# A change to a kernel

A Trainium2 kernel in raw Bass. Each change is traced through the code before it is run; then its result is given, and at the end why.

## The inputs

From the reference program:

~~~python
kernel_name = 'mk_recurrent_d1_jaxref_r8_88a42d'
~~~

The reference program's inputs, by name, type and shape:

~~~text
L0_attn_hidden_states: float32 [8, 512, 256]
L0_attn_Wq: float32 [256, 32, 64]
L0_attn_bq: float32 [32, 64]
L0_attn_Wk: float32 [256, 8, 64]
L0_attn_bk: float32 [8, 64]
L0_attn_Wv: float32 [256, 8, 64]
L0_attn_bv: float32 [8, 64]
L0_attn_Wo: float32 [32, 64, 256]
L0_attn_bo: float32 [256]
L0_attn_sinks: float32 [32]
L0_ffn_weight: float32 [256, 256]
L0_ffn_weight_scale: float32 []
L0_ffn_bias: float32 [256]
~~~

## The kernel

This version passes the check below. Parts that the changes do not touch are left out, as marked.

~~~python
from contextlib import ExitStack
import numpy as np
import concourse.bass as bass
import concourse.mybir as mybir
F32 = mybir.dt.float32
F32R = mybir.dt.float32r
BF16 = mybir.dt.bfloat16
U32 = mybir.dt.uint32
ALU = mybir.AluOpType
ACT = mybir.ActivationFunctionType
AX = mybir.AxisListType
P = 128
BATCH, SEQ, M = 8, 512, 256
HEADS, KV, D = 32, 8, 64
GROUP = HEADS // KV
TILES = SEQ // P
KT = M // P
HALF = D // 2
QUAD = P // HALF
QUADS = KV // QUAD
STEPS = BATCH * KV
NR = GROUP
DV = D + 1
V_SLOTS = KV + 1
W_K, W_V, W_Q = 0, QUADS * 2 * P, QUADS * 2 * P + KV * D
W_ALL = W_Q + KV * 2 * P
WINDOW = 128
WAVELENGTH = 150000.0
SCALE = D ** -0.25
LN_EPS = 1e-5
FP8_MAX, SCALE_EPS = 448.0, 1e-7
MASKED = -1e30
LOWEST = -3e38
EXPONENT_BITS = 0x7F800000
FP8_MIN_NORMAL = 2.0 ** -6
ROUND_TO_4_BITS = 1.5 * 2.0 ** 20
NP = 6
SIGMOID_LOWEST = -87.0
W_CHUNKS, O_CHUNKS = 3 * KT, 4
N_CHUNKS = W_CHUNKS + O_CHUNKS + 1
FFN_CHUNK = W_CHUNKS + 1
ROWS = (BATCH - 1) * TILES
FIRST_CHUNKS = 2 * KT
Q_IN = 16 * 2
K_HIGH_IN = 16 * 4
K_LOW_IN = 16 * 2
BLOCKS = [[k for k in (t - 1, t + 1, t) if 0 <= k < TILES] for t in range(TILES)]
FIRST = [sum(len(b) for b in BLOCKS[:t]) for t in range(TILES + 1)]
CUT = [sum(len(b) - 1 for b in BLOCKS[:t]) for t in range(TILES + 1)]
NB, NCUT = FIRST[-1], CUT[-1]
def upto(eng, sem, count):
    if count > 0:
        eng.wait_ge(sem, count)
def stand_apart(eng, passed):
    eng.sem_inc(passed, 1)
def back(step, q, n):
    return (step, q - n) if q >= n else (step - 1, q - n + TILES)
def real(step):
    return 0 <= step < STEPS
def window(q):
    k0 = max(q - 1, 0)
    return k0, (min(q + 1, TILES - 1) - k0 + 1) * P
# ... lines 63 to 76 left out
def heads_at(it, q):
    return (0, 2, 1, 3) if it >= 0 and q == 0 or it >= 0 and chunk_at(it // KV, it % KV, q) is not None else (0, 1, 2, 3)
def gated_window_attention(nc, x, w_all, b_q, b_k, b_v, w_o, b_o, sinks, w_ffn, w_scale, b_ffn, rope_cos, rope_sin,
# ... lines 80 to 83 left out
    with ExitStack() as ctx:
        def sb(name, shape, dt):
            return ctx.enter_context(nc.sbuf_tensor(name, shape, dt))
# ... lines 87 to 100 left out
        scale_w = sb("scale_w", [P, 1], F32)
        ident = sb("ident", [P, P], F32)
        ident_r = sb("ident_r", [P, P], F32R)
        ident_b = sb("ident_b", [P, P], BF16)
        ones = sb("ones", [1, P], F32)
# ... lines 106 to 112 left out
        gate = sb("gate", [P, TILES, M], F32)
        ffn_e = sb("ffn_e", [P, 2, M], F32)
        stats = sb("stats", [P, TILES, 6], F32)
        moments = sb("moments", [P, TILES, 2], F32)
        var_eps = sb("var_eps", [P, TILES], F32)
        rstd = sb("rstd", [P, TILES], F32)
        x_moments = sb("x_moments", [P, ROWS, 2], F32)
        x_var = sb("x_var", [P, ROWS], F32)
        x_rstd = sb("x_rstd", [P, ROWS], F32)
        x_ends = sb("x_ends", [P, 2 * ROWS + 1], F32)
        eps_all = sb("eps_all", [P, ROWS], F32)
        minus_half_all = sb("minus_half_all", [P, ROWS], F32)
        amax = sb("amax", [P, 1], F32)
        scale_row = sb("scale_row", [1, 4], F32)
        inv_scale = sb("inv_scale", [P, 1], F32)
        q_even = sb("q_even", [P, SEQ], F32)
        q_odd = sb("q_odd", [P, SEQ], F32)
        q_first = sb("q_first", [P, SEQ], F32)
        q_second = sb("q_second", [P, SEQ], F32)
        q_first_hi = sb("q_first_hi", [P, SEQ], F32)
        q_second_hi = sb("q_second_hi", [P, SEQ], F32)
        k_first = sb("k_first", [P, SEQ], F32)
        k_second = sb("k_second", [P, SEQ], F32)
        k_first_hi = sb("k_first_hi", [P, SEQ], F32)
        k_second_hi = sb("k_second_hi", [P, SEQ], F32)
        qT_full = sb("qT_full", [P, 2, GROUP, SEQ], F32R)
        qT_high = sb("qT_high", [P, 2, GROUP, SEQ], F32R)
        kT_high = sb("kT_high", [P, 3, SEQ], F32R)
        kT_low = sb("kT_low", [P, 3, SEQ], F32R)
        v = sb("v", [P, V_SLOTS, TILES, DV], F32)
        neg_parts = sb("neg_parts", [P, 2, 2, NR], F32R)
        junk = sb("junk", [P, 2, 3 * P], BF16)
        row_max = sb("row_max", [P, 2, 2, GROUP], F32)
        sink_exp = sb("sink_exp", [P, 2, TILES, GROUP], F32)
        prob_all = sb("prob_all", [P, NP * GROUP * P], F32)
        prob = prob_all[:, :].rearrange("p (s n) -> p s n", s=NP)
        den = sb("den", [P, GROUP], F32)
        rden = sb("rden", [P, GROUP], F32)
        o_norm = sb("o_norm", [P, GROUP, D], F32)
        oT_hi = sb("oT_hi", [P, 2, KT * P], F32R)
        oT_lo = sb("oT_lo", [P, 2, KT * P], F32R)
        def bank(name):
            return ctx.enter_context(nc.psum_tensor(name, [P, 512], F32))
        ring = [bank(f"ring{i}") for i in range(3)]
        score = [bank(f"score{i}") for i in range(2)]
        pv_bank = bank("pv_bank")
        acc = [bank(f"acc{i}") for i in range(2)]
        pv = pv_bank[:, 0:GROUP * DV].rearrange("p (h d) -> p h d", h=GROUP)
        def sem(name):
            return ctx.enter_context(nc.semaphore(name))
        s_const_in = sem("const_in")
        s_id_memset = sem("id_memset")
        s_id_ready = sem("id_ready")
        s_ones_ready = sem("ones_ready")
        s_w_hi_done = sem("w_hi_done")
        s_w_lo_done = sem("w_lo_done")
        s_late_lo_done = sem("late_lo_done")
        s_w_scaled = sem("w_scaled")
        s_x_got = sem("x_got")
        s_row_bn = sem("row_bn")
        s_row_stat = sem("row_stat")
# ... lines 174 to 226 left out
        s_v_done = sem("v_done")
        s_max_turned_pe = sem("max_turned_pe")
        s_max_rows_done = sem("max_rows_done")
        s_max_pe = sem("max_pe")
        s_max_done = sem("max_done")
# ... lines 232 to 241 left out
        s_oT_lo_done = sem("oT_lo_done")
# ... lines 243 to 262 left out
        def raw(n):
            return spare[chunk_at_first[n]]
        def first_x(m):
            return spare[x_at_first[m - 1]].rearrange("p (t m) -> p t m", m=M)
        @block.sync
        def _(sp):
            def load_first_x(m):
                sp.dma_start(first_x(m), x_rows[m]).then_inc(first_x_in[m - 1], 16)
            def load_chunk(n):
                sp.dma_start(raw(n), chunks[n][0]).then_inc(chunk_in[n], 16)
            def keys_high_in(t):
                quad, r = t // QUAD, slice(t % QUAD, P, QUAD)
                sp.wait_ge(s_k_hi, 2 * quad + 2)
                upto(sp, s_score_pe, NB * (t - 2))
                upto(sp, s_kT_high_in, K_HIGH_IN * t)
                for row, part in ((0, k_first_hi), (HALF, k_second_hi), (D, k_first_hi), (D + HALF, k_second_hi)):
                    sp.dma_start(kT_high[row:row + HALF, t % 3, :].bitcast(F32), part[r, :]).then_inc(s_kT_high_in, 16)
            def keys_low_in(t):
                quad, r = t // QUAD, slice(t % QUAD, P, QUAD)
                sp.wait_ge(s_k_lo, 2 * quad + 2)
                upto(sp, s_score_pe, NB * (t - 2))
                upto(sp, s_kT_low_in, K_LOW_IN * t)
                for row, part in ((0, k_first), (HALF, k_second)):
                    sp.dma_start(kT_low[row:row + HALF, t % 3, :].bitcast(F32), part[r, :]).then_inc(s_kT_low_in, 16)
            def queries_in(a, second):
                row, low, high, ready, done = (HALF, q_second, q_second_hi, s_second_lo, s_qT_second_in) if second else \
                    (0, q_first, q_first_hi, s_first_lo, s_qT_first_in)
                upto(sp, s_score_pe, NB * (a - 1))
                sp.wait_ge(ready, a + 1)
                upto(sp, done, Q_IN * a)
                sp.dma_start(qT_full[row:row + HALF, a % 2, :, :].bitcast(F32), low[:, :]).then_inc(done, 16)
                sp.dma_start(qT_full[D + row:D + row + HALF, a % 2, :, :].bitcast(F32), high[:, :]).then_inc(done, 16)
            def highs_in(b):
                sp.wait_ge(s_qT_first_in, Q_IN * (b + 1))
                sp.wait_ge(s_qT_second_in, Q_IN * (b + 1))
                upto(sp, s_qT_high_in, 16 * b)
                sp.dma_start(qT_high[0:D, b % 2, :, :].bitcast(F32), qT_full[D:2 * D, b % 2, :, :].bitcast(F32)) \
                    .then_inc(s_qT_high_in, 16)
            def result(n, j):
                sp.wait_ge(s_fin_done, n * 2 + j + 1)
                sp.dma_start(out_t[n][:, 2 * j:2 * j + 2, :], x_res[:, 2 * j:2 * j + 2, :]).then_inc(s_out_put, 16)
            def step(it):
# ... lines 305 to 316 left out
                if real(a):
                    queries_in(a, False)
                    queries_in(a, True)
                if real(t) and k == 6:
                    keys_low_in(t)
# ... lines 322 to 357 left out
            queries_in(0, False)
            queries_in(0, True)
            sp.wait_ge(s_row_done, 2)
            load_first_x(7)
# ... lines 362 to 373 left out
        def _(pool):
            nc.gpsimd.memset(ident[:, :], 0.0).then_inc(s_id_memset, 1)
            nc.gpsimd.memset(mask[:, :], 0.0).then_inc(s_id_memset, 1)
            nc.gpsimd.memset(eps_all[:, :], LN_EPS).then_inc(s_id_memset, 1)
# ... lines 378 to 380 left out
            pool.wait_ge(s_id_memset, 5)
            nc.gpsimd.affine_select(out=ident[:, :], in_=ident[:, :], compare_op=ALU.not_equal, fill=1.0, base=0,
                                    pattern=[[-1, P]], channel_multiplier=1).then_inc(s_id_ready, 1)
            nc.gpsimd.affine_select(out=mask[:, 0:P], in_=mask[:, 0:P], compare_op=ALU.is_ge, fill=MASKED, base=0,
# ... lines 385 to 387 left out
            def rstd_of(i):
                pool.wait_ge(s_ln_stat, i + 1)
                nc.gpsimd.tensor_tensor(var_eps[:, :], moments[:, :, 1], eps_all[:, 0:TILES], ALU.add).then_inc(s_ln_eps, 1)
                pool.wait_ge(s_ln_eps, i + 1)
                nc.gpsimd.tensor_tensor(rstd[:, :], var_eps[:, :], minus_half_all[:, 0:TILES], ALU.pow).then_inc(s_ln_rstd, 1)
            def rows_rstd(first, last):
                pool.wait_ge(s_row_stat, last)
                i = slice((first - 1) * TILES, last * TILES)
                nc.gpsimd.tensor_tensor(x_var[:, i], x_moments[:, i, 1], eps_all[:, i], ALU.add).then_inc(s_row_eps, 1)
                pool.wait_ge(s_row_eps, 2 if first > 1 else 1)
                nc.gpsimd.tensor_tensor(x_rstd[:, i], x_var[:, i], minus_half_all[:, i], ALU.pow) \
                    .then_inc(s_row_rstd, 1)
            def chunk_low(n):
                pool.wait_ge(s_w_hi_done, n + 1)
                _, hi, lo = chunks[n]
                nc.gpsimd.tensor_tensor(lo, raw(n), hi.bitcast(F32), ALU.subtract).then_inc(s_late_lo_done, 1)
            def turn_even(a):
                pool.wait_ge(s_even_done, a + 1)
                upto(pool, s_qT_first_in, Q_IN * a)
                upto(pool, s_qT_second_in, Q_IN * a)
                nc.gpsimd.tensor_tensor(q_first[:, :], q_even[:, :], cos[:, :], ALU.mult).then_inc(s_rope, 1)
                nc.gpsimd.tensor_tensor(q_second[:, :], q_even[:, :], sin[:, :], ALU.mult).then_inc(s_rope, 1)
            def turn_odd(a):
                pool.wait_ge(s_odd_done, a + 1)
                nc.gpsimd.tensor_tensor(q_second_hi[:, :], q_odd[:, :], sin[:, :], ALU.mult).then_inc(s_rope, 1)
                pool.wait_ge(s_rope, 6 * a + 3)
                nc.gpsimd.tensor_tensor(q_first[:, :], q_first[:, :], q_second_hi[:, :], ALU.subtract) \
                    .then_inc(s_rope, 1)
            def turn_rest(a):
                nc.gpsimd.tensor_tensor(q_odd[:, :], q_odd[:, :], cos[:, :], ALU.mult).then_inc(s_rope, 1)
                pool.wait_ge(s_rope, 6 * a + 5)
                nc.gpsimd.tensor_tensor(q_second[:, :], q_second[:, :], q_odd[:, :], ALU.add).then_inc(s_rope, 1)
            def first_low(a):
                pool.wait_ge(s_first_hi, a + 1)
                nc.gpsimd.tensor_tensor(q_first[:, :], q_first[:, :], q_first_hi[:, :], ALU.subtract) \
                    .then_inc(s_first_lo, 1)
            def second_low(a):
                pool.wait_ge(s_second_hi, a + 1)
                nc.gpsimd.tensor_tensor(q_second[:, :], q_second[:, :], q_second_hi[:, :], ALU.subtract) \
                    .then_inc(s_second_lo, 1)
            def keys_sum(quad):
                pool.wait_ge(s_k_turned, 4 * quad + 4)
                nc.gpsimd.tensor_tensor(k_first[:, :], k_first[:, :], k_first_hi[:, :], ALU.subtract) \
                    .then_inc(s_k_summed, 1)
                nc.gpsimd.tensor_tensor(k_second[:, :], k_second[:, :], k_second_hi[:, :], ALU.add) \
                    .then_inc(s_k_summed, 1)
            def keys_low(quad):
                pool.wait_ge(s_k_hi, 2 * quad + 2)
                nc.gpsimd.tensor_tensor(k_first[:, :], k_first[:, :], k_first_hi[:, :], ALU.subtract) \
                    .then_inc(s_k_lo, 1)
                nc.gpsimd.tensor_tensor(k_second[:, :], k_second[:, :], k_second_hi[:, :], ALU.subtract) \
                    .then_inc(s_k_lo, 1)
            def finish(n, j):
                pool.wait_ge(s_gated, n * 2 + j + 1)
                pool.wait_ge(s_res_got, 16 * n + 16)
                nc.gpsimd.tensor_tensor(x_res[:, 2 * j:2 * j + 2, :], x_res[:, 2 * j:2 * j + 2, :],
                                        gate[:, 2 * j:2 * j + 2, :], ALU.add).then_inc(s_fin_done, 1)
            def cut(c, q):
                for n, k in enumerate(BLOCKS[q]):
                    if k == q:
                        continue
                    pool.wait_ge(s_exp_done, NB * c + FIRST[q] + n + 1)
                    sign = 1 if k > q else -1
                    pr = prob[:, q % 2 * 3 + n, :].rearrange("p (h n) -> p h n", h=GROUP)
                    stand_apart(pool, s_pool_passed)
                    nc.gpsimd.affine_select(out=pr, in_=pr, compare_op=ALU.is_ge, fill=0.0, base=0,
                                            pattern=[[0, GROUP], [sign, P]], channel_multiplier=-sign) \
                        .then_inc(s_cut_done, 1)
            def step(it):
# ... lines 457 to 505 left out
        def _(act):
            def chunk_high(n):
                act.wait_ge(chunk_in[n], 16)
                if n == FFN_CHUNK:
                    act.wait_ge(s_const_in, 16 * len(consts))
                    nc.scalar.activation(raw(n), raw(n), ACT.Copy, scale=scale_w[:, 0:1]).then_inc(s_w_scaled, 1)
                    act.wait_ge(s_w_scaled, 1)
                nc.scalar.activation(chunks[n][1], raw(n), ACT.Copy).then_inc(s_w_hi_done, 1)
            act.wait_ge(s_id_ready, 3)
            nc.scalar.activation(ident_b[:, :], ident[:, :], ACT.Copy).then_inc(s_id_ready, 1)
            nc.scalar.activation(ident_r[:, :], ident[:, :], ACT.Copy).then_inc(s_id_ready, 1)
            def x_high(m, k):
                act.wait_ge(s_xT_pe, m * KT + k + 1)
                nc.scalar.activation(xT_hi[:, k, :], ring[2 - k][:, :], ACT.Copy).then_inc(s_xT_hi_done, 1)
            def xq_turned(m, k):
                act.wait_ge(s_xqT_pe, m * KT + k + 1)
                nc.scalar.activation(xqT[:, k, :], ring[2 - k][:, :], ACT.Copy).then_inc(s_xqT_done, 1)
            def scale_x(m):
                act.wait_ge(s_inv_ready, 1)
                act.wait_ge(s_xn_done, m + 1)
                act.wait_ge(s_xT_pe, m * KT + KT)
                nc.scalar.activation(x_in[:, :, :], x_in[:, :, :], ACT.Copy, scale=inv_scale[:, 0:1]) \
                    .then_inc(s_x_scaled, 1)
            def ffn_exp(n, j):
                act.wait_ge(s_ffn_clamped, n * 2 + j + 1)
                nc.scalar.activation(ffn_e[:, :, :], ffn_e[:, :, :], ACT.Exp, scale=-1.0) \
                    .then_inc(s_ffn_exp, 1)
            def exps(c, q, n):
                act.wait_ge(s_score_pe, NB * c + FIRST[q] + n + 1)
                nc.scalar.activation(prob[:, q % 2 * 3 + n, :], score[(FIRST[q] + n) % 2][:, :], ACT.Exp) \
                    .then_inc(s_exp_done, 1)
            def even_out(a):
                act.wait_ge(s_q_pe, 2 * a + 1)
                upto(act, s_rope, 6 * (a - 1) + 2)
                nc.scalar.activation(q_even[:, :], ring[1][:, :], ACT.Identity,
                                     bias=q_bias[:, a % KV * 2:a % KV * 2 + 1]).then_inc(s_even_done, 1)
            def odd_out(a):
                act.wait_ge(s_q_pe, 2 * a + 2)
                upto(act, s_rope, 6 * a)
                nc.scalar.activation(q_odd[:, :], ring[1 if a else 0][:, :], ACT.Identity,
                                     bias=q_bias[:, a % KV * 2 + 1:a % KV * 2 + 2]).then_inc(s_odd_done, 1)
            def first_high(a):
                act.wait_ge(s_rope, 6 * a + 4)
                nc.scalar.activation(q_first_hi[:, :].bitcast(F32R), q_first[:, :], ACT.Copy).then_inc(s_first_hi, 1)
            def second_high(a):
                act.wait_ge(s_rope, 6 * a + 6)
                nc.scalar.activation(q_second_hi[:, :].bitcast(F32R), q_second[:, :], ACT.Copy) \
                    .then_inc(s_second_hi, 1)
            def keys_first_high(quad):
                act.wait_ge(s_k_summed, 2 * quad + 2)
                nc.scalar.activation(k_first_hi[:, :].bitcast(F32R), k_first[:, :], ACT.Copy).then_inc(s_k_hi, 1)
            def keys_second_high(quad):
                nc.scalar.activation(k_second_hi[:, :].bitcast(F32R), k_second[:, :], ACT.Copy).then_inc(s_k_hi, 1)
            def max_rows(s, pair):
                act.wait_ge(s_max_turned_pe, 2 * s + pair + 1)
                for h in range(GROUP):
                    last = nc.scalar.activation(qT_high[D:D + NR, s % 2, h, pair * 2 * P:(pair + 1) * 2 * P],
                                                ring[2][0:NR, 0:2 * P], ACT.Copy, scale=ident[0:NR, h:h + 1])
                last.then_inc(s_max_rows_done, 1)
            def sinks_out(s, pair):
                act.wait_ge(s_neg_done, 2 * s + pair + 1)
                for h in range(GROUP):
                    col = s % KV * GROUP + h
                    last = nc.scalar.activation(sink_exp[:, s % 2, 2 * pair:2 * pair + 2, h],
                                                neg_parts[:, pair, :, h].bitcast(F32), ACT.Exp,
                                                bias=sink[:, col:col + 1])
                last.then_inc(s_sink_done, 1)
            def negated(s, pair):
                act.wait_ge(s_max_done, TILES * GROUP * s + 2 * GROUP * (pair + 1))
                upto(act, s_max_turned_pe, 2 * s + pair - 1)
                nc.scalar.activation(neg_parts[:, pair, :, :], row_max[:, pair, :, :], ACT.Copy, scale=-1.0) \
                    .then_inc(s_neg_done, 1)
            def o_high(c, q):
                act.wait_ge(s_oT_pe, TILES * c + q + 1)
                nc.scalar.activation(oT_hi[:, q % 2, :], ring[2][:, 0:KT * P], ACT.Copy).then_inc(s_oT_hi_done, 1)
            def step(it):
                n, k = it // KV, it % KV
                a, b = it + 2, it + 1
                quad = 2 * n + 1 + k // 4
                for q in range(TILES):
                    other = chunk_at(n, k, q)
                    if it == 0 and q == 0:
                        scale_x(0)
                        act.wait_ge(s_late_lo_done, W_CHUNKS - FIRST_CHUNKS)
                        act.wait_ge(s_row_done, BATCH - 1)
                    if q == 0 and real(a):
                        even_out(a)
                    if real(it):
                        exps(it, q, 0)
                        exps(it, q, 1)
                    if q == 0 and real(a):
                        odd_out(a)
                    if q == 1 and real(it):
                        max_rows(it, 1)
                    if q == 3 and real(b):
                        max_rows(b, 0)
                    if q == 3 and it >= 0 and real(a):
                        second_high(a)
                    if other is not None and other[0] == "x":
                        x_high(other[1], 0)
                        x_high(other[1], 1)
# ... lines 607 to 651 left out
        def _(dve):
            def statistics(buf, tiles):
                for t in tiles:
                    nc.vector.bn_stats(stats[:, t, :], buf[:, t, :]).then_inc(s_ln_bn, 1)
            def moments_of(i):
                upto(dve, s_xn_done, i)
                for t in range(TILES):
                    dve.wait_ge(s_ln_bn, TILES * i + t + 1)
                    stand_apart(dve, s_dve_passed)
                    last = nc.vector.bn_aggr(moments[:, t, :], stats[:, t, :])
                last.then_inc(s_ln_stat, 1)
            def normalise(i, buf, tiles):
                dve.wait_ge(s_ln_rstd, i + 1)
                for t in tiles:
                    last = nc.vector.tensor_scalar(buf[:, t, :], buf[:, t, :], moments[:, t, 0:1], rstd[:, t:t + 1],
                                                   ALU.subtract, ALU.mult)
                if TILES - 1 in tiles:
                    last.then_inc(s_xn_done, 1)
# ... lines 670 to 686 left out
            def widest():
                nc.vector.tensor_reduce(x_ends[:, 2 * ROWS:], x_in[:, :, :], AX.XY, ALU.max,
                                        apply_absolute_value=True).then_inc(s_row_self, 1)
                dve.wait_ge(s_row_rstd, 2)
                dve.wait_ge(s_row_done, BATCH - 1)
# ... lines 692 to 697 left out
                dve.wait_ge(s_row_self, 3)
                nc.vector.tensor_reduce(amax[:, :], x_ends[:, :], AX.X, ALU.max, apply_absolute_value=True) \
                    .then_inc(s_amax_done, 1)
            def chunk_low(n):
                dve.wait_ge(s_w_hi_done, n + 1)
                _, hi, lo = chunks[n]
                nc.vector.tensor_tensor(lo, raw(n), hi.bitcast(F32), ALU.subtract).then_inc(s_w_lo_done, 1)
            def exponents(m, j):
                dve.wait_ge(s_x_scaled, m + 1)
                if j:
                    dve.wait_ge(s_xq_done, 2 * m + 1)
                val, big = x_in[:, 2 * j:2 * j + 2, :], ffn_e[:, :, :]
                nc.vector.tensor_scalar(big.bitcast(U32), val.bitcast(U32), EXPONENT_BITS, None,
                                        ALU.bitwise_and).then_inc(s_quant_self, 1)
                dve.wait_ge(s_quant_self, 6 * m + 3 * j + 1)
                nc.vector.tensor_scalar(big, big, FP8_MIN_NORMAL, ROUND_TO_4_BITS, ALU.max, ALU.mult) \
                    .then_inc(s_quant_self, 1)
            def quantise(m, j):
                val, big = x_in[:, 2 * j:2 * j + 2, :], ffn_e[:, :, :]
                dve.wait_ge(s_quant_self, 6 * m + 3 * j + 2)
                nc.vector.tensor_tensor(val, val, big, ALU.add).then_inc(s_quant_self, 1)
            def quantised(m, j):
                val, big = x_in[:, 2 * j:2 * j + 2, :], ffn_e[:, :, :]
                dve.wait_ge(s_quant_self, 6 * m + 3 * j + 3)
                upto(dve, s_xqT_pe, KT * m)
                nc.vector.tensor_tensor(xq[:, 2 * j:2 * j + 2, :], val, big, ALU.subtract).then_inc(s_xq_done, 1)
            def x_low(m, k):
                dve.wait_ge(s_xT_hi_done, KT * m + k + 1)
                nc.vector.tensor_tensor(xT_lo[:, k, :], ring[2 - k][:, :], xT_hi[:, k, :].bitcast(F32),
                                        ALU.subtract).then_inc(s_xT_lo_done, 1)
            def ffn_bias_on(n, j):
                upto(dve, s_fin_done, (n - 1) * 2 + j + 1)
                dve.wait_ge(s_ffn_pe, n * 2 + j + 1)
                nc.vector.tensor_tensor(gate[:, 2 * j:2 * j + 2, :],
                                        ring[2][:, :].rearrange("p (t m) -> p t m", t=2),
                                        ffn_bias[:, :].rearrange("p (a m) -> p a m", a=1)
                                        .broadcast_to([P, 2, M]), ALU.add).then_inc(s_ffn_z, 1)
            def ffn_clamp(n, j):
                dve.wait_ge(s_ffn_z, n * 2 + 2)
                dve.wait_ge(s_xq_done, n * 2 + 2)
                upto(dve, s_gate_done, n * 2 + j)
                nc.vector.tensor_scalar(ffn_e[:, :, :], gate[:, 2 * j:2 * j + 2, :], SIGMOID_LOWEST, None,
                                        ALU.max).then_inc(s_ffn_clamped, 1)
            def ffn_one_more(n, j):
                dve.wait_ge(s_ffn_exp, n * 2 + j + 1)
                nc.vector.tensor_scalar(ffn_e[:, :, :], ffn_e[:, :, :], 1.0, None, ALU.add).then_inc(s_ffn_sum, 1)
            def ffn_invert(n, j, part):
                if part == 0:
                    dve.wait_ge(s_ffn_sum, n * 2 + j + 1)
                e = ffn_e[:, part // 2, part % 2 * P:(part % 2 + 1) * P]
                nc.vector.reciprocal(e, e).then_inc(s_ffn_inverse, 1)
            def ffn_gate(n, j):
                dve.wait_ge(s_ffn_inverse, n * 8 + j * 4 + 4)
                pair = gate[:, 2 * j:2 * j + 2, :]
                nc.vector.tensor_tensor(pair, pair, ffn_e[:, :, :], ALU.mult).then_inc(s_gate_done, 1)
            def gated(n, j):
                if j == 0:
# ... lines 755 to 757 left out
                dve.wait_ge(s_wo_pe, (n + 1) * TILES * KV - TILES + 2 + 2 * j)
                pair = gate[:, 2 * j:2 * j + 2, :]
                sums = ffn_e[:, :, :]
                nc.vector.tensor_tensor(sums, acc[j][:, :].rearrange("p (t m) -> p t m", t=2),
                                        out_bias[:, :].rearrange("p (a m) -> p a m", a=1).broadcast_to([P, 2, M]),
                                        ALU.add).then_inc(s_fin_read, 1)
                dve.wait_ge(s_fin_read, n * 2 + j + 1)
                nc.vector.tensor_tensor(pair, sums, pair, ALU.mult).then_inc(s_gated, 1)
            def keys_turn(quad, odd):
                dve.wait_ge(s_k_pe, 2 * quad + odd + 1)
                bank = ring[0] if quad == 0 and odd else ring[1]
                b = k_bias[:, quad % QUADS * 2 + odd:quad % QUADS * 2 + odd + 1]
                if odd:
# ... lines 771 to 778 left out
            def values(m, t):
                dve.wait_ge(s_v_pe, TILES * m + t + 1)
                last = KV - 1 + m % 2
                nc.vector.tensor_tensor(v[:, 0:KV - 1, t, 0:D],
                                        ring[1][:, 0:(KV - 1) * D].rearrange("p (g d) -> p g d", d=D),
                                        v_bias[:, 0:(KV - 1) * D].rearrange("p (g d) -> p g d", d=D), ALU.add)
                nc.vector.tensor_tensor(v[:, last, t, 0:D], ring[1][:, (KV - 1) * D:], v_bias[:, (KV - 1) * D:],
                                        ALU.add).then_inc(s_v_done, 1)
            def maximum(b, q, h, order):
                dve.wait_ge(s_max_pe, TILES * GROUP * b + GROUP * q + order.index(h) + 1)
                if q % 2 == 0 and h == 0:
                    upto(dve, s_neg_done, 2 * b + q // 2 - 2 + 1)
                k0, cols = window(q)
                m0 = (k0 - q + 1) * P
                stand_apart(dve, s_dve_passed)
                col = b % KV * GROUP + h
                nc.vector.tensor_tensor_reduce(junk[:, h % 2, 0:cols], ring[h % 2][:, 0:cols], mask[:, m0:m0 + cols],
                                               1.0, sink[:, col:col + 1], ALU.add, ALU.max,
                                               row_max[:, q // 2, q % 2, h:h + 1]).then_inc(s_max_done, 1)
            def normalised(c, q):
                i = TILES * c + q
# ... lines 800 to 807 left out
                nc.vector.tensor_tensor(o_norm[:, :, :], pv[:, :, 0:D],
                                        rden[:, :].rearrange("p (h a) -> p h a", a=1).broadcast_to([P, GROUP, D]),
                                        ALU.mult).then_inc(s_norm_done, 1)
            def o_low(c, q):
                dve.wait_ge(s_oT_hi_done, TILES * c + q + 1)
                nc.vector.tensor_tensor(oT_lo[:, q % 2, :], ring[2][:, 0:KT * P], oT_hi[:, q % 2, :].bitcast(F32),
                                        ALU.subtract).then_inc(s_oT_lo_done, 1)
            def largest():
                dve.wait_ge(s_amax_pe, 1)
                nc.vector.tensor_reduce(scale_row[:, 0:1], ring[2][0:1, 0:P], AX.X, ALU.max).then_inc(s_amax_self, 1)
                dve.wait_ge(s_amax_self, 1)
                nc.vector.tensor_scalar(scale_row[:, 1:2], scale_row[:, 0:1], 1.0 / FP8_MAX, SCALE_EPS, ALU.mult,
                                        ALU.max).then_inc(s_amax_self, 1)
                dve.wait_ge(s_amax_self, 2)
                nc.vector.reciprocal(scale_row[:, 2:3], scale_row[:, 1:2]).then_inc(s_amax_self, 1)
                dve.wait_ge(s_scale_pe, 1)
                nc.vector.tensor_copy(inv_scale[:, :], ring[2][:, 0:1]).then_inc(s_inv_ready, 1)
            def beside(it, n, k, q):
                m = n + 1
                if it < 0:
                    if q == 1:
                        survey(7)
                    elif q == 3:
                        widest()
                        largest()
# ... lines 833 to 853 left out
                if 2 <= k <= 5 and n < BATCH:
                    j, slot = k // 2 - 1, k % 2 * TILES + q
                    if slot == 2:
                        ffn_clamp(n, j)
                    elif slot == 3:
                        ffn_one_more(n, j)
                    elif slot == 4:
                        ffn_invert(n, j, 0)
                        ffn_invert(n, j, 1)
                    elif slot >= 6:
                        ffn_invert(n, j, slot - 4)
                if m < BATCH:
                    if (k, q) == (6, 2):
                        exponents(m, 0)
                    elif (k, q) == (6, 3):
                        quantise(m, 0)
                    elif (k, q) == (7, 0):
                        quantised(m, 0)
                        exponents(m, 1)
                    elif (k, q) == (7, 2):
                        quantise(m, 1)
                    elif (k, q) == (7, 3):
                        quantised(m, 1)
            def step(it):
                n, k = it // KV, it % KV
                b = it + 1
                for q in range(TILES):
# ... lines 881 to 890 left out
                    if other is not None and it >= 0:
                        if other[0] == "k":
                            keys_turn(other[1], other[2])
                        elif other[0] == "v":
                            values(other[1], other[2])
                        elif other[0] == "x":
                            x_low(other[1], 0)
                            x_low(other[1], 1)
# ... lines 899 to 929 left out
            for it in range(-1, STEPS + 1):
                step(it)
        @block.tensor
        def _(pe):
            def turn_x(m, k):
                for t in range(TILES):
                    last = nc.tensor.transpose(ring[2 - k][:, t * P:(t + 1) * P], x_in[:, t, k * P:(k + 1) * P],
                                               ident[:, :])
                last.then_inc(s_xT_pe, 1)
            def turn_xq(m, k):
                for t in range(TILES):
                    last = nc.tensor.matmul(ring[2 - k][:, t * P:(t + 1) * P], xq[:, t, k * P:(k + 1) * P],
                                            ident_b[:, :], start=True, stop=True)
                last.then_inc(s_xqT_pe, 1)
            def ffn(n, j):
                pe.wait_ge(s_xqT_done, n * KT + KT)
                if n == 0:
                    pe.wait_ge(s_late_lo_done, FFN_CHUNK + 1 - FIRST_CHUNKS)
                for t in range(2):
                    tile = 2 * j + t
                    for k in range(KT):
                        for part in (ffn_hi, ffn_lo):
                            last = nc.tensor.matmul(ring[2][:, t * M:(t + 1) * M], xqT[:, k, tile * P:(tile + 1) * P],
                                                    part[:, k * M:(k + 1) * M], start=(k == 0 and part is ffn_hi),
                                                    stop=(k == KT - 1 and part is ffn_lo))
                last.then_inc(s_ffn_pe, 1)
            def project(col, done, bank):
                products = [(w, xs, k) for k in range(KT)
                            for w, xs in ((w_hi, xT_hi), (w_lo, xT_hi), (w_hi, xT_lo))]
                for n, (w, xs, k) in enumerate(products):
                    last = nc.tensor.matmul(bank[:, :], w[:, k, col:col + P], xs[:, k, :], start=(n == 0),
                                            stop=(n == len(products) - 1))
                last.then_inc(done, 1)
            def project_values(t):
                products = [(xs, w, k) for k in range(KT)
                            for xs, w in ((xT_hi, w_hi), (xT_hi, w_lo), (xT_lo, w_hi))]
                for n, (xs, w, k) in enumerate(products):
                    last = nc.tensor.matmul(ring[1][:, :], xs[:, k, t * P:(t + 1) * P], w[:, k, W_V:W_V + KV * D],
                                            start=(n == 0), stop=(n == len(products) - 1))
                last.then_inc(s_v_pe, 1)
            def queries(a, odd):
                if a == 0:
                    pe.wait_ge(s_w_lo_done, FIRST_CHUNKS)
                    pe.wait_ge(s_k_turned, 4 if odd else 2)
                elif odd:
                    pe.wait_ge(s_even_done, a + 1)
                else:
                    upto(pe, s_max_done, TILES * GROUP * (a - 1) - GROUP)
                    if a == 1:
                        pe.wait_ge(s_even_done, 1)
                    if a == 4:
                        pe.wait_ge(s_late_lo_done, W_CHUNKS - FIRST_CHUNKS)
                project(W_Q + (a % KV * 2 + odd) * P, s_q_pe, ring[0] if a == 0 and odd else ring[1])
            def turn_max(s, pair):
                pe.wait_ge(s_neg_done, 2 * s + pair + 1)
                upto(pe, s_max_rows_done, 2 * s + pair)
                for t in range(2):
                    last = nc.tensor.matmul(ring[2][0:NR, t * P:(t + 1) * P], neg_parts[:, pair, t, :], ident_r[:, :],
                                            start=True, stop=True)
                last.then_inc(s_max_turned_pe, 1)
            def score_rows(b, q, h, it, slot, order):
                if q == 0 and h == 0:
                    pe.wait_ge(s_qT_first_in, Q_IN * (b + 1))
                    pe.wait_ge(s_qT_second_in, Q_IN * (b + 1))
                    pe.wait_ge(s_kT_high_in, K_HIGH_IN * (b + 1))
                    if b == 0:
                        pe.wait_ge(s_odd_done, 1)
                if h == 1:
                    other = chunk_at(it // KV, it % KV, slot)
                    if slot == 0 and real(it + 2):
                        pe.wait_ge(s_odd_done, it + 3)
                    elif other is not None:
                        ring1_read(other)
                done = TILES * GROUP * b + GROUP * q
                if h == 0:
                    upto(pe, s_max_done, done - GROUP + heads_at(*back(it, slot, 1)).index(2) + 1)
                elif h == 1:
                    upto(pe, s_max_done, done)
                else:
                    pe.wait_ge(s_max_done, done + order.index(h - 2) + 1)
                k0, cols = window(q)
                nc.tensor.matmul(ring[h % 2][:, 0:cols], qT_full[:, b % 2, h, q * P:(q + 1) * P],
                                 kT_high[:, b % 3, k0 * P:k0 * P + cols], start=True, stop=True).then_inc(s_max_pe, 1)
            def ring1_read(other):
                kind, i, j = other
                if kind == "k":
                    pe.wait_ge(s_k_turned, 4 * i + 2 * j + 2)
                elif kind == "v":
                    pe.wait_ge(s_v_done, TILES * i + j + 1)
                elif kind == "x":
                    pe.wait_ge(s_xT_lo_done, KT * i + KT)
                else:
                    pe.wait_ge(s_xqT_done, KT * i + KT)
            def scores(c, q, n):
# ... lines 1024 to 1027 left out
                if n == 0 and q % 2 == 0:
                    pe.wait_ge(s_max_rows_done, 2 * c + q // 2 + 1)
                upto(pe, s_exp_done, NB * c + blk - 1)
                nc.tensor.matmul(score[blk % 2][:, :], kT_high[:, c % 3, k * P:(k + 1) * P],
                                 qT_full[:, c % 2, :, q * P:(q + 1) * P], start=True, stop=False)
                nc.tensor.matmul(score[blk % 2][:, :], kT_low[0:D + NR, c % 3, k * P:(k + 1) * P],
                                 qT_high[0:D + NR, c % 2, :, q * P:(q + 1) * P], start=False, stop=True) \
                    .then_inc(s_score_pe, 1)
            def weigh(c, q, h):
                if h == 0:
                    if c % KV == 0:
                        pe.wait_ge(s_v_done, TILES * (c // KV) + min(q + 2, TILES))
                    pe.wait_ge(s_exp_done, NB * c + FIRST[q + 1])
                    pe.wait_ge(s_cut_done, NCUT * c + CUT[q + 1])
                    upto(pe, s_norm_done, TILES * c + q)
                slot = c % KV if c % KV < KV - 1 else KV - 1 + c // KV % 2
                for n, k in enumerate(BLOCKS[q]):
                    last = nc.tensor.matmul(pv[:, h, :], prob[:, q % 2 * 3 + n, h * P:(h + 1) * P],
                                            v[:, slot, k, :], start=(n == 0), stop=(n == len(BLOCKS[q]) - 1))
                if h == GROUP - 1:
                    last.then_inc(s_pv_pe, 1)
            def turn_o(c, q):
                pe.wait_ge(s_norm_done, TILES * c + q + 1)
                upto(pe, s_oT_lo_done, TILES * c + q)
                o_flat = o_norm[:, :, :].rearrange("p h d -> p (h d)")
                for k in range(KT):
                    last = nc.tensor.transpose(ring[2][:, k * P:(k + 1) * P], o_flat[:, k * P:(k + 1) * P],
                                               ident[:, :])
                last.then_inc(s_oT_pe, 1)
            def out_project(c, q):
                fresh = c % KV == 0 and q % 2 == 0
                if c < KV and c % 2 == 0 and q == 0:
                    pe.wait_ge(s_late_lo_done, (FFN_CHUNK + 1 + c // 2 if c else W_CHUNKS + 1) - FIRST_CHUNKS)
                if fresh:
                    upto(pe, s_fin_read, (c // KV - 1) * 2 + q // 2 + 1)
                pe.wait_ge(s_oT_lo_done, TILES * c + q + 1)
                for k in range(KT):
                    for left, right in ((oT_hi, wo_hi), (oT_hi, wo_lo), (oT_lo, wo_hi)):
                        col = (c % KV * KT + k) * M
                        last = nc.tensor.matmul(acc[q // 2][:, (q % 2) * M:(q % 2 + 1) * M],
                                                left[:, q % 2, k * P:(k + 1) * P], right[:, col:col + M],
                                                start=fresh and k == 0 and left is oT_hi and right is wo_hi, stop=True,
                                                skip_group_check=True)
                last.then_inc(s_wo_pe, 1)
            def largest():
                pe.wait_ge(s_amax_done, 1)
                pe.wait_ge(s_max_rows_done, 1)
                nc.tensor.transpose(ring[2][0:1, 0:P], amax[:, :], ident[:, :]).then_inc(s_amax_pe, 1)
                pe.wait_ge(s_amax_self, 3)
                nc.tensor.matmul(ring[2][:, 0:1], ones[:, :], scale_row[:, 2:3], start=True, stop=True) \
                    .then_inc(s_scale_pe, 1)
            def other_chunk(other, b, q):
                kind, i, j = other
                upto(pe, s_max_done, TILES * GROUP * b + GROUP * q)
                if kind == "k":
                    project(W_K + (i % QUADS * 2 + j) * P, s_k_pe, ring[1])
                elif kind == "v":
                    if i == 0 and j == 0:
                        pe.wait_ge(s_odd_done, 2)
                    if i == 0 and j > 0:
                        pe.wait_ge(s_v_done, j)
                    project_values(j)
                elif kind == "x":
                    turn_x(i, 1)
                else:
                    turn_xq(i, 1)
            def step(it):
                n, k = it // KV, it % KV
                b = it + 1
                for q in range(TILES):
                    other = chunk_at(n, k, q)
                    c1, c2, c3 = back(it, q, 1), back(it, q, 2), back(it, q, 3)
                    r, tile = back(it + 1, q, 1)
                    def ring2_free():
                        if real(c3[0]):
                            pe.wait_ge(s_oT_lo_done, TILES * c3[0] + c3[1] + 1)
                        elif it == 0 and q == 2:
                            pe.wait_ge(s_max_rows_done, 2)
                    def row(h):
                        if real(r):
                            score_rows(r, tile, h, it, q, heads_at(it, q))
                    def weighed(h):
                        if real(c1[0]):
                            weigh(*c1, h)
                    def maxima_turn():
                        if q == 1 and real(it):
                            ring2_free()
                            if it == 0:
                                pe.wait_ge(s_inv_ready, 1)
                            turn_max(it, 1)
                        if q == 3 and real(b):
                            ring2_free()
                            turn_max(b, 0)
                    def heads_turn():
                        if real(c2[0]):
                            if q == 1 and real(it):
                                pe.wait_ge(s_max_rows_done, 2 * it + 2)
                            if q == 3 and real(b):
                                pe.wait_ge(s_max_rows_done, 2 * b + 1)
                            if other is not None and other[0] == "x":
                                pe.wait_ge(s_xT_lo_done, KT * other[1] + 1)
                            if other is not None and other[0] == "xq":
                                pe.wait_ge(s_xqT_done, KT * n + 1)
                            if (k, q) in ((1, 0), (1, 2)) and n < BATCH:
                                pe.wait_ge(s_ffn_z, 2 * n + q // 2 + 1)
                            turn_o(*c2)
                    def extra():
                        if (k, q) in ((1, 0), (1, 2)) and 0 <= n < BATCH:
                            ring2_free()
                            ffn(n, q // 2)
                        if other is not None:
                            if other[0] == "x":
                                pe.wait_ge(s_xn_done, other[1] + 1)
                                ring2_free()
                                turn_x(other[1], 0)
                            if other[0] == "xq":
                                pe.wait_ge(s_xq_done, 2 * n + 2)
                                ring2_free()
                                turn_xq(n, 0)
                            other_chunk(other, r, tile)
                    def third():
                        if real(it) and len(BLOCKS[q]) > 2:
                            scores(it, q, 2)
                    if q == 0 and real(it + 2):
                        queries(it + 2, 0)
                    if real(it):
                        scores(it, q, 0)
                    if it == -1:
                        extra()
                    row(0)
                    if real(it):
                        scores(it, q, 1)
                    if q == 0 and real(it + 2):
                        queries(it + 2, 1)
                    maxima_turn()
                    if heads_at(it, q)[1] == 2:
                        if it >= 0:
                            extra()
                        weighed(0)
                        third()
                        row(2)
                        weighed(1)
                        row(1)
                        weighed(2)
                        heads_turn()
                        if q == 3:
                            row(3)
                            weighed(3)
                        else:
                            weighed(3)
                            row(3)
                    else:
                        row(1)
                        if it >= 0:
                            extra()
                        weighed(0)
                        third()
                        row(2)
                        weighed(1)
                        row(3)
                        if it == -1 and q == 3:
                            largest()
                        weighed(2)
                        heads_turn()
                        weighed(3)
                    if real(c3[0]):
                        out_project(*c3)
            pe.wait_ge(s_id_ready, 5)
            pe.wait_ge(s_ones_ready, 2)
            pe.wait_ge(s_xn_done, 1)
            turn_x(0, 0)
            turn_x(0, 1)
            pe.wait_ge(s_xT_lo_done, KT)
            pe.wait_ge(s_w_lo_done, KT)
            project(W_K, s_k_pe, ring[1])
            project(W_K + P, s_k_pe, ring[0])
            queries(0, 0)
            queries(0, 1)
            for it in range(-1, STEPS + 1):
                step(it)
def kernel(L0_attn_hidden_states, L0_attn_Wq, L0_attn_bq, L0_attn_Wk, L0_attn_bk, L0_attn_Wv, L0_attn_bv, L0_attn_Wo,
           L0_attn_bo, L0_attn_sinks, L0_ffn_weight, L0_ffn_weight_scale, L0_ffn_bias):
    import concourse.bacc as bacc
    from concourse.bass_utils import run_bass_kernel_spmd
    def host(a):
        return np.asarray(a)
    wq = host(L0_attn_Wq).reshape(KT, P, KV, GROUP, HALF, 2).transpose(0, 1, 2, 5, 4, 3).reshape(KT, P, KV * 2 * P)
    wk = host(L0_attn_Wk).reshape(KT, P, QUADS, QUAD, HALF, 2).transpose(0, 1, 2, 5, 4, 3) \
        .reshape(KT, P, QUADS * 2 * P)
    wv = host(L0_attn_Wv).reshape(KT, P, KV * D)
    w_all = np.concatenate([wk, wv, wq], axis=2)
    b_q = host(L0_attn_bq).reshape(KV, GROUP, HALF, 2).transpose(2, 1, 0, 3).reshape(P, KV * 2)
    b_k = host(L0_attn_bk).reshape(QUADS, QUAD, HALF, 2).transpose(2, 1, 0, 3).reshape(P, QUADS * 2)
    w_o = host(L0_attn_Wo).reshape(KV * KT, P, M).transpose(1, 0, 2).reshape(P, KV * KT * M)
    w_ffn = host(L0_ffn_weight).T.reshape(KT, P, M).transpose(1, 0, 2).reshape(P, KT * M)
    inv_freq = np.float32(1.0) / np.float32(WAVELENGTH) ** (np.arange(D // 2, dtype=np.float32) * np.float32(2.0) / D)
# ... lines 1224 to 1232 left out
    args = [nc.dram_tensor(n, a.shape, mybir.dt.from_np(a.dtype), kind="ExternalInput").ap()
            for n, a in arrays.items()]
    out = nc.dram_tensor("out", (BATCH, SEQ, M), F32, kind="ExternalOutput").ap()
# ... lines 1236 to 1239 left out
~~~

## The check

Each version is built for the chip and then run in the instruction-level simulator with its race detector on. The run must end, and the outputs must be finite and agree with the reference within bounds. A version can fail by a data race, a semaphore race, a deadlock, NaN or inf, wrong values, a read of memory that it has not written, or a refusal by the build. The simulator fills memory that was never written with NaN and refuses most reads of bytes that still belong to an earlier tile.

## Change 1, to the kernel above

~~~diff
--- before.py
+++ after.py
@@ -19,7 +19,7 @@
 QUAD = P // HALF
 QUADS = KV // QUAD
 STEPS = BATCH * KV
-NR = GROUP
+NR = 2 * GROUP
 DV = D + 1
 V_SLOTS = KV + 1
 W_K, W_V, W_Q = 0, QUADS * 2 * P, QUADS * 2 * P + KV * D
@@ -140,7 +140,7 @@
         kT_high = sb("kT_high", [P, 3, SEQ], F32R)
         kT_low = sb("kT_low", [P, 3, SEQ], F32R)
         v = sb("v", [P, V_SLOTS, TILES, DV], F32)
-        neg_parts = sb("neg_parts", [P, 2, 2, NR], F32R)
+        neg_parts = sb("neg_parts", [P, 2, NR], F32R)
         junk = sb("junk", [P, 2, 3 * P], BF16)
         row_max = sb("row_max", [P, 2, 2, GROUP], F32)
         sink_exp = sb("sink_exp", [P, 2, TILES, GROUP], F32)
@@ -558,22 +558,25 @@
                 nc.scalar.activation(k_second_hi[:, :].bitcast(F32R), k_second[:, :], ACT.Copy).then_inc(s_k_hi, 1)
             def max_rows(s, pair):
                 act.wait_ge(s_max_turned_pe, 2 * s + pair + 1)
-                for h in range(GROUP):
-                    last = nc.scalar.activation(qT_high[D:D + NR, s % 2, h, pair * 2 * P:(pair + 1) * 2 * P],
-                                                ring[2][0:NR, 0:2 * P], ACT.Copy, scale=ident[0:NR, h:h + 1])
+                for t in range(2):
+                    for h in range(GROUP):
+                        i, q = t * GROUP + h, 2 * pair + t
+                        last = nc.scalar.activation(qT_high[D:D + NR, s % 2, h, q * P:(q + 1) * P],
+                                                    ring[2][0:NR, 2 * P:3 * P], ACT.Copy, scale=ident[0:NR, i:i + 1])
                 last.then_inc(s_max_rows_done, 1)
             def sinks_out(s, pair):
                 act.wait_ge(s_neg_done, 2 * s + pair + 1)
                 for h in range(GROUP):
                     col = s % KV * GROUP + h
                     last = nc.scalar.activation(sink_exp[:, s % 2, 2 * pair:2 * pair + 2, h],
-                                                neg_parts[:, pair, :, h].bitcast(F32), ACT.Exp,
+                                                neg_parts[:, pair, h:NR:GROUP].bitcast(F32), ACT.Exp,
                                                 bias=sink[:, col:col + 1])
                 last.then_inc(s_sink_done, 1)
             def negated(s, pair):
                 act.wait_ge(s_max_done, TILES * GROUP * s + 2 * GROUP * (pair + 1))
                 upto(act, s_max_turned_pe, 2 * s + pair - 1)
-                nc.scalar.activation(neg_parts[:, pair, :, :], row_max[:, pair, :, :], ACT.Copy, scale=-1.0) \
+                nc.scalar.activation(neg_parts[:, pair, :], row_max[:, pair, :, :].rearrange("p t h -> p (t h)"),
+                                     ACT.Copy, scale=-1.0) \
                     .then_inc(s_neg_done, 1)
             def o_high(c, q):
                 act.wait_ge(s_oT_pe, TILES * c + q + 1)
@@ -983,10 +986,8 @@
             def turn_max(s, pair):
                 pe.wait_ge(s_neg_done, 2 * s + pair + 1)
                 upto(pe, s_max_rows_done, 2 * s + pair)
-                for t in range(2):
-                    last = nc.tensor.matmul(ring[2][0:NR, t * P:(t + 1) * P], neg_parts[:, pair, t, :], ident_r[:, :],
-                                            start=True, stop=True)
-                last.then_inc(s_max_turned_pe, 1)
+                nc.tensor.matmul(ring[2][0:NR, 2 * P:3 * P], neg_parts[:, pair, :], ident_r[:, :],
+                                 start=True, stop=True).then_inc(s_max_turned_pe, 1)
             def score_rows(b, q, h, it, slot, order):
                 if q == 0 and h == 0:
                     pe.wait_ge(s_qT_first_in, Q_IN * (b + 1))
@@ -1111,19 +1112,14 @@
                             weigh(*c1, h)
                     def maxima_turn():
                         if q == 1 and real(it):
-                            ring2_free()
                             if it == 0:
                                 pe.wait_ge(s_inv_ready, 1)
                             turn_max(it, 1)
                         if q == 3 and real(b):
-                            ring2_free()
                             turn_max(b, 0)
                     def heads_turn():
                         if real(c2[0]):
-                            if q == 1 and real(it):
-                                pe.wait_ge(s_max_rows_done, 2 * it + 2)
-                            if q == 3 and real(b):
-                                pe.wait_ge(s_max_rows_done, 2 * b + 1)
+                            ring2_free()
                             if other is not None and other[0] == "x":
                                 pe.wait_ge(s_xT_lo_done, KT * other[1] + 1)
                             if other is not None and other[0] == "xq":
~~~

### Trace

1. The hunks in order.
- `NR` goes from 4 to 8: partition ranges `D:D + NR` of `qT_high`, `0:D + NR` of `kT_low` and `qT_high` in `scores`, `0:NR` of `ring[2]`.
- `neg_parts` becomes `[P, 2, 8]`, the same 16 elements per partition.
- `max_rows`: eight activations per pair, reading `ring[2][0:8, 256:384]`, scale `ident[0:8, i]`, writing `qT_high[64:72, s % 2, h, q*P:(q+1)*P]`.
- `sinks_out`: reads `neg_parts[:, pair, h:8:4]`.
- `negated`: writes `neg_parts[:, pair, :]` from `row_max` flattened as `(t h)`.
- `turn_max`: one matmul into `ring[2][0:8, 256:384]`, one increment of `s_max_turned_pe`.
- `maxima_turn`: both `ring2_free()` calls removed.
- `heads_turn`: the two `s_max_rows_done` waits replaced by `ring2_free()`.

2. Values. `maximum` writes `row_max[:, q // 2, q % 2, h]`, so the flattened column is `t * 4 + h`, the `i` of `max_rows`. The matmul has lhsT `[128, 8]` and rhs `ident_r` `[128, 128]`, giving `[8, 128]`: row i holds the negated maxima of tile t, head h. Scaling by `ident[0:8, i]` keeps row i and zeroes the other seven. For pair 1, t = 1, h = 2: i = 6, q = 3, columns 384:512 of head 2. `h:8:4` gives columns h and h + 4, tiles 0 and 1, matching `sink_exp[..., 2*pair:2*pair+2, h]`. The indexing agrees throughout.

3. Operands. The output starts at partition 0 and spans 128 fp32 columns inside one bank. The second matmul of `scores` now contracts over 72 partitions, under 128. ScalarE reads PSUM partitions 0:8 and writes SBUF from partition 64, the start used before. Semaphore counts hold: one increment of `s_max_turned_pe` and one of `s_max_rows_done` per pair.

4. Are the four new contraction rows written? `qT_high[68:72]` is written by `max_rows` for both tiles of the pair, and `scores` waits `s_max_rows_done >= 2 * c + q // 2 + 1`. `kT_low[68:72]` must hold ones: `keys_low_in` writes only rows 0:32 and 32:64, and the line that fills rows from 64 up is left out, so this point is not decided here.

5. Who uses `ring[2]`, and in which partitions? `turn_o` writes `ring[2][:, k*P:(k+1)*P]` from TensorE, all 128 partitions, columns 0:256. `o_high` (ScalarE) and `o_low` (VectorE) read `ring[2][:, 0:KT * P]`, all partitions. `turn_max` writes and `max_rows` reads partitions 0:8, columns 256:384. The columns are disjoint, but the bank is the same and partitions 0:8 lie in quadrant 0, which the others also cover. The Trainium skill, "PSUM — Partial Sum Buffer", states that two engines on one bank and quadrant at once collide even on disjoint columns, and that guards go by bank and quadrant, not address.

6. Step it = -1, q = 3 (b = 0). `turn_max(0, 0)` waits `s_neg_done >= 1`. The removed `ring2_free()` had c3 = (-1, 0), not real, and it is not 0, so no wait is lost. `largest()` keeps `pe.wait_ge(s_max_rows_done, 1)`. `heads_turn` has c2 = (-1, 1), not real. This trip is ordered as before.

7. Step it = 0, q = 0 and 1. c2 is (-1, 2) and (-1, 3), so no `turn_o`. At q = 1 `turn_max(0, 1)` waits `s_inv_ready >= 1`, which follows VectorE's last read in `largest`, and `s_max_rows_done >= 1`. Nothing else in TensorE's printed schedule writes the bank.

8. Step it = 0, q = 2. `scores(0, 2, 0)` waits `s_max_rows_done >= 2`, and `ring2_free()` in `heads_turn` (c3 = (-1, 3), it == 0, q == 2) waits for the same. `turn_o(0, 0)` then writes the bank after `max_rows(0, 1)` and raises `s_oT_pe` to 1. `o_high(0, 0)` waits for 1, and `o_low(0, 0)` waits `s_oT_hi_done >= 1` and raises `s_oT_lo_done` to 1.

9. Step it = 0, q = 3 (b = 1): is `turn_max(1, 0)` ordered after `o_low(0, 0)`? c3 = (0, 0), so the removed call waited `s_oT_lo_done >= 1`. The TensorE waits that remain between `turn_o(0, 0)` and this matmul are: `weigh(0, 1, 3)` none; `row(3)` on `s_max_done` for tile 1 of b = 1; no `out_project` at q = 2, as c3 is not real; `scores` on `s_exp_done`; `row(0)` on `s_max_done`; `turn_max` on `s_neg_done >= 3` and `s_max_rows_done >= 2`. None names `s_oT_lo_done`. `s_neg_done >= 3` follows `s_max_done >= 16 + 8 = 24`, the maxima of tile 1, issued in slot q = 2. An indirect order would need `o_low(0, 0)` ahead of the last of those maxima on VectorE. The VectorE `step` lines that place `o_low` are left out, so this overlap is possible but not settled by the print.

10. Same slot: is `turn_o(0, 1)` ordered against `max_rows(1, 0)`? `max_rows(1, 0)` waits `s_max_turned_pe >= 3`, reads the bank eight times and raises `s_max_rows_done` to 3. The old line was `pe.wait_ge(s_max_rows_done, 2 * b + 1)`, which is 3. The new `ring2_free()` waits `s_oT_lo_done >= 1`, and `turn_o` waits `s_norm_done >= 2` and `s_oT_lo_done >= 1`. These come from VectorE.

11. Does an indirect chain close step 10? On ScalarE at q = 3 the printed order is `exps(0, 3, 0)`, `exps(0, 3, 1)`, then `max_rows(1, 0)`. BLOCKS[3] = [2, 3], so `third()` issues nothing. `weigh(0, 2, 0)` waits `s_exp_done >= FIRST[3] = 2 + 3 + 3 = 8`, the exps of tile 2, all ahead of `max_rows`. `row` waits `s_max_done`, and `maximum(1, 2, 0)` waits `upto(s_neg_done, 2)`, met earlier. There is also `s_oT_lo_done >= 1`, which follows `o_high(0, 0)`. The position of `o_high` in ScalarE's `step` is left out. No printed wait ties the TensorE write to the completion of `max_rows(1, 0)`, whose only signal is `s_max_rows_done`. The next wait for 3 is in `scores(1, 0, 0)`, after `turn_o(0, 1)`.

12. Middle and last trips. At it = 10, q = 1: `turn_max(10, 1)` loses `s_oT_lo_done >= 4 * 9 + 2 + 1 = 39`, and `turn_o(9, 3)` loses `s_max_rows_done >= 22`. At it = 63, q = 1 the lost values are 251 and 128. The two gaps recur twice per step, well over a hundred times.

13. Deadlock? The added wait in `heads_turn`, `TILES * c3[0] + c3[1] + 1`, equals the `TILES * c + q` that `turn_o` already waits for: at it = 0, q = 3 both are 1. No new cycle forms. `neg_parts` keeps its guards `s_neg_done` and `upto(act, s_max_turned_pe, 2 * s + pair - 1)`.

14. Weighing. Indexing, operands and counts are sound, and the `kT_low` rows are undecided. The printed lines drop both direct guards on the bank of `ring[2]`, on the strength of disjoint columns: TensorE's `turn_max` write against VectorE's `o_low` read, and TensorE's `turn_o` write against ScalarE's `max_rows` reads, both in quadrant 0. A pass would need unseen queue positions to order both pairs on every trip. The forecast is a PSUM bank conflict on `ring[2]`, first reachable at it = 0, q = 3.

Verdict before the run: it fails with a data race (chance of passing: 17 in 100).

### Result

The version failed with a data race.

~~~text
PsumBankConflict: PSUM bank conflict (core 0): PE WRITE(ring2) and the earlier Activation READ(ring2) both use PSUM bank 2, partitions 0-31, and nothing orders them: the earlier instruction is Activation instruction #76 and engine PE is only synchronized with Activation instructions through #66.
Prior Instruction I-4328 : ACT Activation out=[dt.float32r@qT_high_set+265856:[[4096, 8], [1, 128]]] in=[dt.float32@ring2_set+256:[[512, 8], [1, 128]], 0, dt.float32@ident_set+7:[[128, 8], [1, 1]], 0] func=ActivationFunctionType.Copy  update:S[max_rows_done]++1
Current Instruction I-16133 :  PE Matmult wait:S[oT_lo_done]>=1 out=[dt.float32@ring2_set:[[512, 128], [1, 128]]] in=[dt.float32@ident_set:[[128, 128], [1, 128]], dt.float32@o_norm_set:[[256, 128], [1, 128]]] start_tensor_calc=True stop_tensor_calc=True is_transpose=True tile_size=(128, 128) tile_position=(0, 0) 
~~~

## Trying a fix

Steps 10 and 11 found it: the PE write waiting on `oT_lo_done` >= 1 is `turn_o(0, 1)`; Activation #76, with `ident_set+7`, is the last read of `max_rows(1, 0)`, beyond #66. The repair restores its `s_max_rows_done` guard and step 9's `ring2_free()` calls.

~~~diff
--- before.py
+++ after.py
@@ -1113,12 +1113,17 @@
                     def maxima_turn():
                         if q == 1 and real(it):
+                            ring2_free()
                             if it == 0:
                                 pe.wait_ge(s_inv_ready, 1)
                             turn_max(it, 1)
                         if q == 3 and real(b):
+                            ring2_free()
                             turn_max(b, 0)
                     def heads_turn():
                         if real(c2[0]):
-                            ring2_free()
+                            if q == 1 and real(it):
+                                pe.wait_ge(s_max_rows_done, 2 * it + 2)
+                            if q == 3 and real(b):
+                                pe.wait_ge(s_max_rows_done, 2 * b + 1)
                             if other is not None and other[0] == "x":
                                 pe.wait_ge(s_xT_lo_done, KT * other[1] + 1)
~~~

Both directions on the bank of `ring[2]` are ordered again, and every count matches the passing kernel, since each pair still raises each semaphore once. `turn_o` already holds the `s_oT_lo_done` wait dropped from `heads_turn`. The single matmul and its columns 256:384 stay. The fill of `kT_low[68:72]` is in a left-out line. Chance of passing: 86 in 100.

The patched version passed the check.

The run confirms that the restored guards remove the reported conflict (not run on a chip) and that `kT_low[68:72]` causes no failure there. The patch cures the fault: `turn_o` again waits for the last read of `max_rows`. The single matmul and its columns 256:384 stay; the overlap of transposes with those reads is given up. The `ring2_free()` calls, for step 9's pair, were not tested alone, so their need is not proven.

## Why change 1 failed

The rule that decides the case is in the Trainium skill, "PSUM — Partial Sum Buffer": two engines must be kept apart per bank and 32-partition quadrant, even on disjoint columns. Before the change, the two `s_max_rows_done` waits in `heads_turn` protected these lines.

A chip would be harmed too: where the accesses overlap in time, that page reports a `PSUM_COLLISION` error and wrong data for the colliding reader (not run).

The trace in hindsight. Steps 5, 10 and 11 decided it, and they hold: they named the reported pair and the lost wait for 3.

The message settles step 11's doubt about `o_high`: no indirect chain reaches #76. Step 4's doubt is settled for the simulator, since the patched version keeps `NR = 2 * GROUP` and passes. Step 9's second pair, `turn_max` against `o_low`, is not reported at it = 0, q = 3, and for later trips it stays undecided; the patched version orders it directly, as `ring2_free()` is back in `maxima_turn`.

Step 9's list of remaining waits rested on left-out lines of `scores` without saying so.

To carry over. When a change moves a PSUM operand to free columns of the same bank and drops waits on that ground, check each pair of engines that still shares the bank and quadrant, and find the wait, direct or through a chain of waits, that orders the earlier engine's access, a read or a write, before the other engine's next one.
